# A change to a kernel

A Trainium2 kernel in raw Bass. Each change is traced through the code before it is run; then its result is given, and at the end why.

## The inputs

From the reference program:

~~~python
kernel_name = 'mk_xattn_ffn_d2_seqx_r8_2a8dde'
~~~

The reference program's inputs, by name, type and shape:

~~~text
x: float32 [2, 512, 128]
ctx_1024: float32 [2, 154, 128]
mask_BxS2_bk0: bool [2, 154]
L0_xattn_Wq: float32 [128, 128]
L0_xattn_bq: float32 [128]
L0_xattn_Wk: float32 [128, 128]
L0_xattn_bk: float32 [128]
L0_xattn_Wv: float32 [128, 128]
L0_xattn_bv: float32 [128]
L0_xattn_Wo: float32 [128, 128]
L0_xattn_bo: float32 [128]
L0_xattn_gamma: float32 [128]
L0_xattn_beta: float32 [128]
L0_ffn_wf: float32 [128, 128]
L0_ffn_uf: float32 [128, 128]
L0_ffn_bf: float32 [128]
L0_ffn_wi: float32 [128, 128]
L0_ffn_ui: float32 [128, 128]
L0_ffn_bi: float32 [128]
L0_ffn_wc: float32 [128, 128]
L0_ffn_uc: float32 [128, 128]
L0_ffn_bc: float32 [128]
L0_ffn_wo: float32 [128, 128]
L0_ffn_uo: float32 [128, 128]
L0_ffn_bo: float32 [128]
L0_ffn_in_c: float32 [128]
L1_xattn_Wq: float32 [128, 128]
L1_xattn_bq: float32 [128]
L1_xattn_Wkv: float32 [128, 256]
L1_xattn_bkv: float32 [256]
L1_xattn_Wo: float32 [128, 128]
L1_xattn_bo: float32 [128]
L1_ffn_Wg: float32 [128, 8]
L1_ffn_bg: float32 [8]
L1_ffn_W1: float32 [8, 128, 256]
L1_ffn_b1: float32 [8, 256]
L1_ffn_W2: float32 [8, 256, 128]
L1_ffn_b2: float32 [8, 128]
~~~

## The kernel

This version passes the check below. Parts that the changes do not touch are left out, as marked.

~~~python
from contextlib import ExitStack
import concourse.bass as bass
from concourse import mybir
P = 128
NB = 2
NJ = 4
T = NJ * P
TK = 154
KB = 32
TKP = P + KB
KR = TK - P
H = 16
HD = P // H
HG = 4
HQ = H // HG
GW = 32
HALVES = ((0, 9), (9, 7))
E = 8
HC = 2
BP = 64
EPS_LN = 1e-5
EPS_DEN = 1e-6
MASKED = -3e38
QK_SCALE = float(HD) ** -0.5
SLOTS = ((0, 0), (0, 1), (1, 0), (1, 1), (0, 2), (2, 0))
ROW_MASK = len(SLOTS) * HD
ROW_MAX = ROW_MASK + 1
ROWS_SCORE = ROW_MASK + 1
ROWS_ALL = ROW_MAX + 3
# ... lines 30 to 34 left out
ALU = mybir.AluOpType
ACT = mybir.ActivationFunctionType
AX = mybir.AxisListType
W_FFN = ("wf", "wi", "wc", "uf", "ui", "uc", "wo", "uo")
C_BQ0, C_BF, C_BI, C_BC, C_INC, C_BOF, C_BK1, C_BQ1, C_B1 = 0, 1, 2, 3, 4, 5, 6, 7, 8
N_COLS = C_B1 + E * HC
R_BO0, R_GAMMA, R_BETA, R_BO1, R_BG = 0, P, 2 * P, 3 * P, 4 * P
R_BK0, R_BV0, R_BV1 = R_BG + E, R_BG + E + P, R_BG + E + 2 * P
N_ROWS = R_BV1 + P
LN_X, LN_R, LN_X1, LN_X2, LN_X3 = range(5)
N_LN = 5
NJ_DVE = 2
T_NORM0, T_NORM1, T_NORM2, T_NORM3, T_TURN, T_PROJ, T_IN, T_GATE, T_PICK, T_COMB = range(10)
UNIT_PE = {1: (0, T_NORM0), 3: (0, T_NORM1), 4: (0, T_NORM2), 5: (0, T_NORM3), 7: (0, T_TURN), 9: (0, T_PROJ),
           11: (1, T_NORM0), 13: (0, T_IN), 15: (0, T_GATE), 18: (1, T_NORM1), 19: (0, T_COMB), 21: (1, T_NORM2)}
UNIT_ACT = {8: (0, T_PROJ), 13: (0, T_IN), 15: (0, T_GATE), 20: (0, T_COMB)}
UNIT_DVE = {1: (0, T_NORM0), 3: (0, T_NORM1), 4: (0, T_NORM2), 5: (0, T_NORM3), 9: (0, T_PROJ), 11: (1, T_NORM0),
            12: (0, T_IN), 15: (0, T_GATE), 16: (0, T_PICK), 18: (1, T_NORM1), 21: (1, T_NORM2)}
TAIL_PE = {1: T_TURN, 2: T_PROJ, 4: T_IN, 5: T_GATE, 7: T_COMB}
TAIL_ACT = {1: T_PROJ, 4: T_IN, 5: T_GATE, 7: T_COMB}
TAIL_DVE = {1: T_PROJ, 2: T_IN, 4: T_GATE, 5: T_PICK}
TAIL_LN = 2
LN_X3_UNIT = 10
LAG = 4
def two_blocks(nc, x, ctxt, mask, w_ctx, w_l0, w_ffn, w_l1, cols, rows, w1, w2, b2, out):
    with ExitStack() as ctx:
        def sb(name, shape, dt=F32):
            return ctx.enter_context(nc.sbuf_tensor(name, shape, dt))
        bank = [ctx.enter_context(nc.psum_tensor(f"bank{i}", [P, 512], F32)) for i in range(8)]
        def sem(name):
            return ctx.enter_context(nc.semaphore(name))
# ... lines 66 to 86 left out
        ident = sb("ident", [P, P])
        ident_b = sb("ident_b", [P, P], BF16)
        ones_b = sb("ones_b", [3, T], BF16)
        exp_warm = sb("exp_warm", [1, 1])
# ... lines 91 to 126 left out
        NPR = 2 * (HG + 1)
# ... lines 128 to 181 left out
        NCB = 3
        comb_b = w1_s[:].rearrange("p e h -> p (e h)")[:, 0:NCB * T].rearrange("p (n t) -> p n t", t=T)
        NH = NB * 3
# ... lines 185 to 206 left out
        v_ready = sem("v_ready")
        k1_ready = sem("k1_ready")
        den_ready = sem("den_ready")
        rden_ready = sem("rden_ready")
# ... lines 211 to 213 left out
        ctx_rep_ready = sem("ctx_rep_ready")
        var_ready = sem("var_ready")
        mean_ready = sem("mean_ready")
        rstd_ready = sem("rstd_ready")
        mean_rstd_ready = sem("mean_rstd_ready")
        ctx_a_mm = sem("ctx_a_mm")
# ... lines 220 to 224 left out
        v0_ready = sem("v0_ready")
        v1_ready = sem("v1_ready")
        kv0_mm = sem("kv0_mm")
        kv0_ready = sem("kv0_ready")
# ... lines 229 to 245 left out
        z_ready = sem("z_ready")
        z_ready_act = sem("z_ready_act")
        z_tr = sem("z_tr")
        z_f_ready = sem("z_f_ready")
        gates_mm = sem("gates_mm")
        gates_act = sem("gates_act")
        cell_ready = sem("cell_ready")
        uo_ready = sem("uo_ready")
        h_mm = sem("h_mm")
        h_act = sem("h_act")
        h_tr = sem("h_tr")
        x2_ready = sem("x2_ready")
        s_ready = sem("s_ready")
        s_ready_act = sem("s_ready_act")
        s_tr = sem("s_tr")
        s_f_ready = sem("s_f_ready")
        q1_mm = sem("q1_mm")
        q_parts = sem("q_parts")
        q_stacked = [sem(f"q_stacked{b}") for b in range(NB)]
        score_mm = sem("score_mm")
        max_taken = sem("max_taken")
        nm_parts = sem("nm_parts")
        nm_tr = sem("nm_tr")
        nm_f_ready = sem("nm_f_ready")
        nm_stacked = [[sem(f"nm_stacked{b}_{k}") for k in range(2)] for b in range(NB)]
        st_mm = sem("st_mm")
        prob_ready = sem("prob_ready")
        pv_mm = sem("pv_mm")
        o_ev_ready = sem("o_ev_ready")
        o_normed = sem("o_normed")
        o_turned = sem("o_turned")
        o_ready = sem("o_ready")
        o_tr = sem("o_tr")
        o_f_ready = sem("o_f_ready")
        att1_mm = sem("att1_mm")
        x2_bo_ready = sem("x2_bo_ready")
        x3_ready = sem("x3_ready")
# ... lines 283 to 309 left out
        UPB = H + HQ
        UNITS = [(hq, i) for hq in range(HQ) for i in range(HG + 1)]
        UNITS_ALL = NB * UPB
        RING = (0, 1, 6, 7)
        PV = (4, 5)
        TB = (2, 3)
        XP = ((4, 5), (2, 3))
        OUT = ((0, slice(0, NJ), XP[0][1]), (1, slice(0, NJ // 2), XP[1][1]), (1, slice(NJ // 2, NJ), XP[0][0]))
        GROUPS = [(b, k, j, g, min(3, h0 + n - g)) for b in range(NB) for k, (h0, n) in enumerate(HALVES)
                  for j in range(NJ) for g in range(h0, h0 + n, 3)]
        END = [[sum(v[:2] <= (b, k) for v in GROUPS) for k in range(2)] for b in range(NB)]
        ITEMS = []
        for n in range(END[0][0], len(GROUPS)):
            ITEMS.append(n)
            for b in range(NB):
# ... lines 325 to 328 left out
        ALONE = 7
        PER_UNIT = {u: 1 + (u % 2 if u < UPB else 0) for u in range(UNITS_ALL)}
        def items_after(u):
            lo = ALONE + sum(PER_UNIT[v] for v in range(u)) if u >= 0 else 0
            return range(lo, min(len(ITEMS), lo + (PER_UNIT[u] if u >= 0 else ALONE)))
        def bank_of(n):
            return RING[n % 4] if n < END[0][0] else TB[ITEMS.index(n) % 2]
        def pv_done(u):
            return u // (HG + 1) * 2 + (2 if u % (HG + 1) == HG else 1)
        def lo_on_pool(n, c):
            return n != NB * E - 1 and (c == 0 or n % 2 == 0 or n < E)
        def lo_counts(n):
            at = [lo_on_pool(v // HC, v % HC) for v in range(n)]
            return sum(at), n - sum(at)
        block = ctx.enter_context(nc.Block())
        @block.sync
        def _(sp):
            for b in range(NB):
                sp.dma_start(x_t[:, b], x[b].rearrange("(p j) d -> p j d", j=NJ)).then_inc(ld_x[b], 16)
            sp.dma_start(row[:], rows.partition_broadcast(P)).then_inc(ld_row, 16)
            sp.dma_start(w0_s[:], w_l0).then_inc(ld_w0, 16)
            sp.dma_start(wf_s[:], w_ffn).then_inc(ld_wf, 16)
            sp.dma_start(w3_s[:], w_l1).then_inc(ld_w3, 16)
            for p in range(3):
                sp.dma_start(b2_s[p * E:(p + 1) * E], b2).then_inc(ld_b2, 16)
            sp.dma_start(w1_s[:], w1.rearrange("e d h -> d e h")).then_inc(ld_w1, 16)
            sp.wait_ge(mask_ready, 1)
            for b in range(NB):
                sp.dma_start(q_stack[BP * b + ROW_MASK:BP * b + ROW_MASK + 1],
                             ones_b[0:1, :].rearrange("p (o t) -> p o t", o=1).broadcast_to([1, H, T]))\
                  .then_inc(q_stacked[b], 16)
                sp.dma_start(k_stack[BP * b + ROW_MAX:BP * b + ROW_MAX + 3],
                             ones_b[:, 0:TKP].rearrange("p (o t) -> p o t", o=1).broadcast_to([3, H, TKP]))\
                  .then_inc(k_stacked[b], 16)
            sp.wait_ge(k_parts, 1)
            for b in range(NB):
                for s, (_, kp) in enumerate(SLOTS):
                    sp.dma_start(k_stack[BP * b + HD * s:BP * b + HD * s + HD], k_part[:, b, kp])\
                      .then_inc(k_stacked[b], 16)
                sp.dma_start(k_stack[BP * b + ROW_MASK:BP * b + ROW_MASK + 1],
                             mask_b[0:1, b:b + 1, :].broadcast_to([1, H, TKP])).then_inc(k_stacked[b], 16)
            for b in range(NB):
                for part in range(3):
                    sp.wait_ge(q_parts, 3 * b + part + 1)
                    for s, (qp, _) in enumerate(SLOTS):
                        if qp == part:
                            sp.dma_start(q_stack[BP * b + HD * s:BP * b + HD * s + HD], q_part[:, b, qp])\
                              .then_inc(q_stacked[b], 16)
            for b in range(NB):
                for k, (h0, n) in enumerate(HALVES):
                    sp.wait_ge(nm_f_ready, 2 * b + k + 1)
                    sp.dma_start(q_stack[BP * b + ROW_MAX:BP * b + ROW_MAX + 3, h0:h0 + n], nm_f[k][:])\
                      .then_inc(nm_stacked[b][k], 16)
            for k, (b, tiles, _) in enumerate(OUT):
                sp.wait_ge(res_ready, k + 1)
                sp.dma_start(out[b].rearrange("(p j) d -> p j d", j=NJ)[:, tiles], res[:, b, tiles]).then_inc(stored, 16)
            sp.wait_ge(stored, 16 * len(OUT))
        @block.gpsimd
        def _(pool):
            steps = [0]
            def link(ins):
                steps[0] += 1
                ins.then_inc(pool_step, 1)
                pool.wait_ge(pool_step, steps[0])
            link(pool.memset(ident[:], 0.0))
            link(pool.affine_select(out=ident[:], in_=ident[:], compare_op=ALU.not_equal, fill=1.0,
                                    base=0, pattern=[[-1, P]], channel_multiplier=1))
            pool.memset(m_half[:], -0.5).then_inc(consts_ready, 1)
            pool.tensor_copy(ident_b[:], ident[:]).then_inc(consts_ready, 1)
            pool.iota(iota_u[:], pattern=[[1, E]], base=0, channel_multiplier=0).then_inc(consts_ready, 1)
            pool.wait_ge(consts_ready, 3)
            def rstd_of(n, b):
                k = n * NB + b
                pool.wait_ge(var_ready, k + 1)
                pool.tensor_tensor(rstd[:, n, b], vare[:, n, b], m_half[:], ALU.pow).then_inc(rstd_ready, 1)
                pool.wait_ge(rstd_ready, k + 1)
                pool.wait_ge(mean_ready, k + 1)
                pool.tensor_tensor(mean_rstd[:, n, b], neg_mean[:, n, b], rstd[:, n, b], ALU.mult)\
                    .then_inc(mean_rstd_ready, 1)
            def weight_lo(k):
                pool.wait_ge(w_hi, k + 1)
                w, h, lo = (w1_s, w1_h, w1_l) if k < 4 else (w2_s, w2_h, w2_l)
                s = slice(2 * (k % 4), 2 * (k % 4) + 2)
                pool.tensor_tensor(lo[:, s], w[:, s], h[:, s].bitcast(F32), ALU.subtract).then_inc(w_lo, 1)
            def add_rows(dst, src, off, b, done):
                v = row[:, off:off + P].rearrange("p (o d) -> p o d", o=1).broadcast_to([P, NJ, P])
                pool.tensor_tensor(dst[:, b], src[:, b], v, ALU.add).then_inc(done, 1)
            for b in range(NB):
                rstd_of(LN_X, b)
            pool.wait_ge(ld_row, 16)
            for b in range(NB):
                pool.wait_ge(ld_x[b], 16)
                add_rows(x_beta, x_t, R_BETA, b, x_beta_ready)
            pool.wait_ge(k1_ready, 1)
            link(pool.tensor_copy(k_part[:, :, 0], k1[:]))
            link(pool.tensor_tensor(k_r1[:], k1[:], k_part[:, :, 0], ALU.subtract))
# ... lines 425 to 430 left out
            for b in range(NB):
                rstd_of(LN_R, b)
            for b in range(NB):
                rstd_of(LN_X1, b)
            pool.wait_ge(v_pad, 1)
            for b in range(NB):
                pool.wait_ge(v1_ready, b + 1)
                bv = row[:, R_BV1:R_BV1 + P].rearrange("p (o d) -> p o d", o=1).broadcast_to([P, 2, P])
                link(pool.tensor_tensor(v_a[:, b, :, 0:HD], v1[:, b, 0].rearrange("p (h d) -> p h d", d=HD),
                                        bv[:, 0].rearrange("p (h d) -> p h d", d=HD), ALU.add))
# ... lines 441 to 451 left out
            for b in range(NB):
                rstd_of(LN_X2, b)
            for b in range(NB):
                add_rows(x2_bo, x2, R_BO1, b, x2_bo_ready)
            def rows_of(k):
                return ident[0:3 * E, k * E:(k + 1) * E].rearrange("p (e o) -> p e o", o=1)\
                    .broadcast_to([3 * E, E, P])
            link(pool.tensor_tensor(pick_e[:], rows_of(0), rows_of(1), ALU.add))
            link(pool.tensor_tensor(pick_e[:], pick_e[:], rows_of(2), ALU.add))
# ... lines 461 to 467 left out
            def hidden_lo(b, e):
                for c in range(HC):
                    if not lo_on_pool(b * E + e, c):
                        continue
                    g = (b * E + e) * HC + c
                    pool.wait_ge(hid_hi[c], b * E + e + 1)
                    if g >= NH:
                        pool.wait_ge(y_mm, (g - NH) // HC + 1)
                    pool.tensor_tensor(hid_l[:, g % NH], hid[:, g % NH], hid_h[:, g % NH].bitcast(F32),
                                       ALU.subtract).then_inc(hid_lo_pool, 1)
# ... lines 478 to 487 left out
        def _(act):
# ... lines 489 to 491 left out
            act.dma_start(mask_u[:, :, 0:TK], mask).then_inc(ld_mask, 16)
            def copy_out(src, dst, ready, n, done):
                act.wait_ge(ready, n)
                nc.scalar.activation(dst, src, ACT.Copy).then_inc(done, 1)
            def weight_hi(k):
                act.wait_ge(ld_w1 if k < 4 else ld_w2, 16)
                w, h = (w1_s, w1_h) if k < 4 else (w2_s, w2_h)
                s = slice(2 * (k % 4), 2 * (k % 4) + 2)
                nc.scalar.activation(h[:, s], w[:, s], ACT.Copy).then_inc(w_hi, 1)
            def values_out(b):
                act.wait_ge(v0_ready, b + 1)
                nc.scalar.activation(v1[:, b, 0], bank[b][:, 2 * P:3 * P], ACT.Copy)
                nc.scalar.activation(v1[:, b, 1], bank[2 + b][:, 2 * P:3 * P], ACT.Copy).then_inc(v1_ready, 1)
            def normalise(n, b, src, dst, ready, first=NJ_DVE):
                act.wait_ge(mean_rstd_ready, n * NB + b + 1)
                for j in range(first, NJ):
                    last = nc.scalar.activation(dst[:, b, j], src(b, j), ACT.Identity,
                                                bias=mean_rstd[:, n, b, j:j + 1], scale=rstd[:, n, b, j:j + 1])
                last.then_inc(ready, 1)
            def key_exp(b):
                act.wait_ge(k0_neg, b + 1)
                nc.scalar.activation(k0_e[:, b], k0_m[:, b], ACT.Exp).then_inc(k0_exp, 1)
            def query_exp(b):
                act.wait_ge(q0_mm, b + 1)
                if b == 0:
                    act.wait_ge(bq0_ready, 1)
                nc.scalar.activation(q_m[:, b], bank[6 + b][:], ACT.Relu, bias=bq0_neg[:], scale=-1.0)\
                  .then_inc(q0_neg, 1)
                act.wait_ge(q0_neg, b + 1)
                nc.scalar.activation(q_e[:, b], q_m[:, b], ACT.Exp, scale=-1.0).then_inc(q0_exp, 1)
            def denominator(b):
                act.wait_ge(kv0_ready, b + 1)
                act.wait_ge(q0_ready, b + 1)
                nc.scalar.activation(den[:, b], q0[:, b], ACT.Identity, bias=eps_den[:],
                                     scale=kv0[:, b, P:P + 1]).then_inc(den_ready, 1)
# ... lines 527 to 534 left out
            nc.scalar.activation(k1[:], bank[5][:, 0:NB * TKP].rearrange("p (b k) -> p b k", b=NB), ACT.Identity,
                                 bias=col[:, C_BK1:C_BK1 + 1], scale=1.0).then_inc(k1_ready, 1)
            query_exp(0)
            key_exp(1)
# ... lines 539 to 548 left out
            act.wait_ge(r_ready, 2)
            normalise(LN_R, 1, lambda b, j: y_t[:, b, j], y_t, y_ready, 0)
            for b in range(NB):
                normalise(LN_X1, b, lambda b, j: x1[:, b, j], z_n, z_ready_act)
                if b == 0:
                    copy_out(bank[6][:], z_f[:, 0], z_tr, 1, z_f_ready)
            for b in range(NB):
                act.wait_ge(k_stacked[b], 16 * (len(SLOTS) + 2))
            for step in range(NB):
                bias = gate0 if step == 0 else gate1
                for g in range(3):
                    if step == 0 and g == 2:
                        copy_out(bank[7][:], z_f[:, 1], z_tr, 2, z_f_ready)
                    act.wait_ge(gates_mm, 3 * step + g + 1)
                    nc.scalar.activation(g_act[:, step, g], bank[3 * step + g][:], ACT.Tanh,
                                         bias=bias[:, g:g + 1], scale=1.0 if g == 2 else 0.5).then_inc(gates_act, 1)
            for b in range(NB):
                act.wait_ge(h_mm, b + 1)
                nc.scalar.activation(h_f[:, b], bank[b][:], ACT.Tanh, bias=col[:, C_BOF:C_BOF + 1],
                                     scale=1.0).then_inc(h_act, 1)
            for b in range(NB):
                normalise(LN_X2, b, lambda b, j: x2[:, b, j], s_n, s_ready_act)
                copy_out(bank[2 + b][:], s_f[:, b], s_tr, b + 1, s_f_ready)
            for k in range(4, 8):
                weight_hi(k)
            def max_out(b, k):
                n = 3 * HALVES[k][1]
                if b == 1:
                    act.wait_ge(nm_stacked[0][k], 16)
                src = bank[TB[ITEMS.index((b, k)) % 2]]
                copy_out(src[0:n, 0:T // 2].bitcast(BF16), nm_f[k][:], nm_tr, 2 * b + k + 1, nm_f_ready)
            def exps(u):
                act.wait_ge(st_mm, u + 1)
                if u >= NPR:
                    act.wait_ge(pv_mm, pv_done(u - NPR))
                nc.scalar.activation(prob[:, u % NPR], bank[RING[u % 4]][:], ACT.Exp).then_inc(prob_ready, 1)
            def group_out(m):
                b, hq = divmod(m, HQ)
                act.wait_ge(pv_mm, pv_done(b * UPB + hq * (HG + 1) + HG))
                nc.scalar.activation(o_ev[b][hq], bank[PV[m % 2]][:], ACT.Copy).then_inc(o_ev_ready, 1)
# ... lines 589 to 601 left out
            def spread_comb(n):
                b = n // E
                act.wait_ge(comb_b_mm, n + 1)
                if n >= NCB:
                    act.wait_ge(weighted, (n - NCB + 1) * HC)
                nc.scalar.activation(comb_b[:, n % NCB], bank[XP[b][1]][:], ACT.Copy).then_inc(comb_b_ready, 1)
            def hidden(n):
                b, e = divmod(n, E)
                for c in range(HC):
                    g = n * HC + c
                    act.wait_ge(h1_mm, g + 1)
                    if g >= NH:
                        act.wait_ge(y_mm, (g - NH) // HC + 1)
                        n_pool, n_dve = lo_counts(g - NH + 1)
                        act.wait_ge(hid_lo_pool, n_pool)
                        if n_dve:
                            act.wait_ge(hid_lo_dve, n_dve)
                    v = e * HC + c
                    nc.scalar.activation(hid[:, g % NH], bank[RING[g % 4]][:], ACT.Relu,
                                         bias=col[:, C_B1 + v:C_B1 + v + 1], scale=1.0).then_inc(hid_full, 1)
            def hidden_hi(n):
                g = n * HC + 1
                act.wait_ge(weighted, g + 1)
                nc.scalar.activation(hid_h[:, g % NH], hid[:, g % NH], ACT.Copy).then_inc(hid_hi[1], 1)
            act.wait_ge(q_stacked[1], 16 * (len(SLOTS) + 1))
            for u in range(-1, UNITS_ALL + LAG + 1):
                if 0 <= u < UNITS_ALL:
                    exps(u)
                if u < UNITS_ALL:
                    for i in items_after(u):
                        if isinstance(ITEMS[i], tuple):
                            max_out(*ITEMS[i])
                if u == UNITS_ALL + 2:
                    hidden(0)
                m, late = divmod(u - LAG - 1, HG + 1)
                if late == HG and m >= 0:
                    group_out(m)
                if u - UPB in UNIT_ACT:
                    tail(*UNIT_ACT[u - UPB])
            for n in range(NB * E + 1):
                if n < NB * E:
                    spread_comb(n)
                    if n > 0:
                        hidden(n)
                if TAIL_ACT.get(n) == T_COMB:
                    tail(1, T_COMB)
                if n >= 1:
                    hidden_hi(n - 1)
                if n in TAIL_ACT and TAIL_ACT[n] != T_COMB:
                    tail(1, TAIL_ACT[n])
                if n == E + 2:
                    copy_out(bank[XP[0][0]][:], y_f[:, 0], y_mm, E, y_f_ready)
            for k, (_, tiles, _) in enumerate(OUT[1:]):
                c = slice(tiles.start * P, tiles.stop * P)
                copy_out(bank[XP[1][0]][:, c], y_f[:, 1, c], y_mm, NB * E, y_f_ready)
        @block.tensor
        def _(pe):
            def transposes(dst, src, done):
                for j in range(NJ):
                    last = pe.transpose(dst[:, j * P:(j + 1) * P], src[:, j], ident[:])
                last.then_inc(done, 1)
            pe.wait_ge(ld_ctx, 32)
            pe.wait_ge(pad_ready, 1)
            for b in range(NB):
                pe.matmul(bank[b][:, 0:3 * P], ctx_t[:, b, 0:P], wc_s[:, 0:3 * P], start=True, stop=True)\
                  .then_inc(ctx_a_mm, 1)
                if b == 0:
                    pe.wait_ge(ctx_rep_ready, 1)
                pe.matmul(bank[2 + b][:, 0:3 * P], ctx_rep[:, b], wc_s[:, 0:3 * P], start=True, stop=True)\
                  .then_inc(ctx_b_mm, 1)
            pe.wait_ge(consts_ready, 3)
            for b in range(NB):
                pe.wait_ge(a_ready, b + 1)
                pe.wait_ge(a_ready_act, b + 1)
                transposes(bank[6 + b], a_n[:, b], a_tr)
                if b == 0:
                    pe.matmul(bank[5][:, 0:NB * TKP], wc_s[:, 3 * P:4 * P], ctx_t[:], start=True, stop=True)\
                      .then_inc(k1_mm, 1)
                pe.wait_ge(ld_w0, 16)
                pe.wait_ge(a_f_ready, b + 1)
                pe.matmul(bank[6 + b][:], w0_s[:, 0:P], a_f[:, b], start=True, stop=True).then_inc(q0_mm, 1)
                pe.wait_ge(k0_ready, b + 1)
                pe.wait_ge(v0_ready, b + 1)
                if b == 1:
                    pe.wait_ge(k1_ready, 1)
                o = bank[4 + b][:, 0:P + 1]
                pe.matmul(o, k0[:, b, 0], v0[:, b, 0], start=True, stop=False)
                pe.matmul(o, k0[0:KR, b, 1], v0[0:KR, b, 1], start=False, stop=True).then_inc(kv0_mm, 1)
            def numerator(b):
                pe.wait_ge(kv0_ready, b + 1)
                pe.wait_ge(q0_ready, b + 1)
                pe.matmul(bank[6 + b][:], kv0[:, b, 0:P], q0[:, b], start=True, stop=True).then_inc(num_mm, 1)
            def project(b):
                pe.wait_ge(u_ready, b + 1)
                for j in range(NJ):
                    last = pe.matmul(bank[4 + b][:, j * P:(j + 1) * P], u_f[:, b, j * P:(j + 1) * P],
                                     w0_s[:, P:2 * P], start=True, stop=True)
                last.then_inc(att0_mm, 1)
            numerator(0)
            numerator(1)
            project(0)
            pe.wait_ge(v1_ready, NB)
            pe.wait_ge(ld_wf, 16)
            pe.wait_ge(ld_col, 16)
            for g in range(3):
                last = pe.matmul(bank[1][:, g:g + 1], wf_s[:, (3 + g) * P:(4 + g) * P], col[:, C_INC:C_INC + 1],
                                 start=True, stop=True)
            last.then_inc(gate_c_mm, 1)
            project(1)
            pe.wait_ge(gate_c_ready, 1)
            pe.wait_ge(z_ready, 1)
            pe.wait_ge(z_ready_act, 1)
            transposes(bank[6], z_n[:, 0], z_tr)
            for step in range(NB):
                pe.wait_ge(z_f_ready, step + 1)
                for g in range(3):
                    mm = pe.matmul(bank[3 * step + g][:], wf_s[:, g * P:(g + 1) * P], z_f[:, step],
                                   start=True, stop=step == 0)
                    if step == 0:
                        mm.then_inc(gates_mm, 1)
                        if g == 1:
                            pe.wait_ge(z_ready, 2)
                            pe.wait_ge(z_ready_act, 2)
                            transposes(bank[7], z_n[:, 1], z_tr)
            for b in range(NB):
                pe.wait_ge(gates_act, b + 1)
                pe.matmul(bank[b][:], wf_s[:, 6 * P:7 * P], z_f[:, b], start=True, stop=False)
            pe.wait_ge(cell_ready, 1)
            for g in range(3):
                pe.matmul(bank[3 + g][:], wf_s[:, (3 + g) * P:(4 + g) * P], cell[:, 0], start=False, stop=True)\
                  .then_inc(gates_mm, 1)
            pe.wait_ge(uo_ready, 1)
            pe.wait_ge(cell_ready, 2)
            for b in range(NB):
                pe.matmul(bank[b][:], uo_half[:], cell[:, 1], start=False, stop=True).then_inc(h_mm, 1)
            for b in range(NB):
                pe.wait_ge(h_act, b + 1)
                for j in range(NJ):
                    last = pe.transpose(bank[6 + b][:, j * P:(j + 1) * P], h_f[:, b, j * P:(j + 1) * P], ident[:])
                last.then_inc(h_tr, 1)
            pe.wait_ge(gates_act, 6)
            pe.wait_ge(ld_w3, 16)
            for b in range(NB):
                pe.wait_ge(s_ready, b + 1)
                pe.wait_ge(s_ready_act, b + 1)
                transposes(bank[2 + b], s_n[:, b], s_tr)
                pe.wait_ge(s_f_ready, b + 1)
                pe.matmul(bank[4 + b][:], w3_s[:, 0:P], s_f[:, b], start=True, stop=True).then_inc(q1_mm, 1)
            def scores(n):
                b, _, j, h0, nh = GROUPS[n]
                for i in range(nh):
                    last = pe.matmul(bank[bank_of(n)][:, i * TK:(i + 1) * TK],
                                     q_stack[BP * b:BP * b + ROWS_SCORE, h0 + i, j * P:(j + 1) * P],
                                     k_stack[BP * b:BP * b + ROWS_SCORE, h0 + i, 0:TK], start=True, stop=True)
                last.then_inc(score_mm, 1)
            def max_turn(b, k):
                pe.wait_ge(nm_parts, 2 * b + k + 1)
                nm_ps = bank[TB[ITEMS.index((b, k)) % 2]][0:3 * HALVES[k][1], 0:T // 2].bitcast(BF16)
                for j in range(NJ):
                    last = pe.transpose(nm_ps[:, j * P:(j + 1) * P], nm_part[k][:, b, j], ident_b[:])
                last.then_inc(nm_tr, 1)
            def item(i):
                if i >= 2:
                    before = ITEMS[i - 2]
                    if isinstance(before, tuple):
                        pe.wait_ge(nm_f_ready, 2 * before[0] + before[1] + 1)
                    else:
                        pe.wait_ge(max_taken, before + 1)
                it = ITEMS[i]
                if isinstance(it, tuple):
                    max_turn(*it)
                else:
                    if it == END[0][1]:
                        pe.wait_ge(q_stacked[1], 16 * (len(SLOTS) + 1))
                        pe.wait_ge(k_stacked[1], 16 * (len(SLOTS) + 2))
                    scores(it)
            def st(u):
                b, n = divmod(u, UPB)
                hq, i = UNITS[n]
                pe.wait_ge(nm_stacked[b][0], 16)
                if hq * HG + (i if i < HG else HG - 1) >= HALVES[1][0]:
                    pe.wait_ge(nm_stacked[b][1], 16)
                if u < 4:
                    pe.wait_ge(max_taken, END[0][0])
                else:
                    pe.wait_ge(prob_ready, u - 3)
                o = bank[RING[u % 4]]
                if i < HG:
                    last = pe.matmul(o[:], k_stack[BP * b:BP * b + ROWS_ALL, hq * HG + i, 0:P],
                                     q_stack[BP * b:BP * b + ROWS_ALL, hq * HG + i], start=True, stop=True)
                else:
                    for g in range(HG):
                        last = pe.matmul(o[KB * g:KB * g + KB], k_stack[BP * b:BP * b + ROWS_ALL, hq * HG + g, P:TKP],
                                         q_stack[BP * b:BP * b + ROWS_ALL, hq * HG + g], start=True, stop=True)
                last.then_inc(st_mm, 1)
            def pv(u):
# ... lines 798 to 804 left out
                if i == HG - 1:
                    if m == 0:
                        pe.wait_ge(v_ready, 1)
                        pe.wait_ge(q_parts, 3 * NB)
                    if m >= 2:
                        pe.wait_ge(o_ev_ready, m - 1)
                    for g in range(HG):
                        last = pe.matmul(o[GW * g:GW * g + GW], v_a[:, b, hq * HG + g], prob[:, (u - i + g) % NPR],
                                         start=True, stop=False)
                else:
                    last = pe.matmul(o[:], v_b[:, b, hq], prob[:, u % NPR], start=False, stop=True)
                last.then_inc(pv_mm, 1)
            def tail(b, piece):
                first, second = (bank[i] for i in TB)
                if piece <= T_NORM3:
# ... lines 820 to 823 left out
                    if b == 0 and hq == 0:
                        pe.wait_ge(max_taken, len(GROUPS))
                    if b == 0 and hq == 1:
                        pe.wait_ge(nm_f_ready, 2 * NB)
# ... lines 828 to 836 left out
                elif piece == T_PROJ:
                    pe.wait_ge(o_f_ready, b + 1)
                    for j in range(NJ):
                        last = pe.matmul(second[:, j * P:(j + 1) * P], o_f[:, b, j * P:(j + 1) * P],
                                         w3_s[:, P:2 * P], start=True, stop=True)
                    last.then_inc(att1_mm, 1)
                elif piece == T_IN:
# ... lines 844 to 846 left out
                elif piece == T_GATE:
                    pe.wait_ge(e_f_ready, b + 1)
                    for j in range(NJ):
                        last = pe.matmul(second[:, j * E:(j + 1) * E], e_f[:, b, j * P:(j + 1) * P],
                                         w3_s[:, 2 * P:2 * P + E], start=True, stop=True)
                    last.then_inc(logit_mm, 1)
                elif piece == T_COMB:
# ... lines 854 to 856 left out
                    for j in range(NJ):
                        last = pe.transpose(comb_ps[:, j * P:(j + 1) * P], comb_part[:, b, j], ident_b[:])
                    last.then_inc(comb_tr, 1)
            def comb_spread(n):
                b, e = divmod(n, E)
                if e == 0:
                    pe.wait_ge(comb_f_ready, b + 1)
                    pe.wait_ge(o_ev_ready, NB * HQ)
                else:
                    pe.wait_ge(comb_b_ready, n)
                pe.matmul(bank[XP[b][1]][:], pick_e[:, e], comb_f[:, b], start=True, stop=True)\
                  .then_inc(comb_b_mm, 1)
            def up(n):
# ... lines 870 to 872 left out
                for c in range(HC):
# ... lines 874 to 880 left out
                    wh, wl = w1_h[:, e, c * P:(c + 1) * P], w1_l[:, e, c * P:(c + 1) * P]
                    pe.matmul(o, wh, e_h[:, b], start=True, stop=False)
                    pe.matmul(o, wh, e_l[:, b], start=False, stop=False)
                    pe.matmul(o, wl, e_h[:, b], start=False, stop=True).then_inc(h1_mm, 1)
            def down(n):
                b, e = divmod(n, E)
# ... lines 887 to 891 left out
                for c in range(HC):
                    g = n * HC + c
                    pe.wait_ge(hid_hi[c], n + 1)
                    n_pool, n_dve = lo_counts(g + 1)
                    pe.wait_ge(hid_lo_pool, n_pool)
                    if n_dve:
                        pe.wait_ge(hid_lo_dve, n_dve)
                    hh, hl = hid_h[:, g % NH], hid_l[:, g % NH]
                    pe.matmul(y, w2_h[:, e, c], hh, start=False, stop=False)
                    pe.matmul(y, w2_l[:, e, c], hh, start=False, stop=False)
                    last = pe.matmul(y, w2_h[:, e, c], hl, start=False, stop=e == E - 1 and c == HC - 1)
                last.then_inc(y_mm, 1)
            def y_turn(k):
                b, tiles, to = OUT[k]
                pe.wait_ge(y_f_ready, k + 1)
                for j in range(tiles.start, tiles.stop):
                    last = pe.transpose(bank[to][:, j * P:(j + 1) * P], y_f[:, b, j * P:(j + 1) * P], ident[:])
                last.then_inc(y_tr, 1)
            pe.wait_ge(q_stacked[0], 16 * (len(SLOTS) + 1))
            pe.wait_ge(k_stacked[0], 16 * (len(SLOTS) + 2))
            pe.wait_ge(x2_ready, NB)
            for n in range(END[0][0]):
                if n >= 4:
                    pe.wait_ge(max_taken, n - 3)
                scores(n)
            for u in range(-1, UNITS_ALL + LAG):
                if 0 <= u < UNITS_ALL:
                    st(u)
                if u == UNITS_ALL + 2:
                    up(0)
                if u >= LAG:
                    pv(u - LAG)
                if u < UNITS_ALL:
                    for i in items_after(u):
                        item(i)
                if u - UPB in UNIT_PE:
                    tail(*UNIT_PE[u - UPB])
            up(1)
            tail(1, T_NORM3)
            pe.wait_ge(w_lo, 8)
            comb_spread(0)
            for n in range(NB * E + 2):
                if 2 <= n < NB * E:
                    up(n)
# ... lines 936 to 946 left out
        def _(dve):
            steps = [0]
            def link(ins):
                steps[0] += 1
                ins.then_inc(dve_step, 1)
                dve.wait_ge(dve_step, steps[0])
            def ln_stats(n, b, src):
                for j in range(NJ):
                    last = dve.bn_stats(stats[:, n, b, j], src[:, j])
                link(last)
                for j in range(NJ):
                    last = dve.bn_aggr(mv[:, n, b, j], stats[:, n, b, j])
                link(last)
                dve.tensor_scalar(vare[:, n, b], mv[:, n, b, :, 1], EPS_LN, None, ALU.add).then_inc(var_ready, 1)
                dve.tensor_scalar(neg_mean[:, n, b], mv[:, n, b, :, 0], -1.0, None, ALU.mult).then_inc(mean_ready, 1)
            def ln_apply(n, b, src, dst, tiles=NJ):
                dve.wait_ge(rstd_ready, n * NB + b + 1)
                for j in range(tiles):
                    last = dve.scalar_tensor_tensor(out=dst[:, b, j], in0=src[:, b, j], scalar=mv[:, n, b, j, 0:1],
                                                    in1=rstd[:, n, b, j:j + 1].broadcast_to([P, P]),
                                                    op0=ALU.subtract, op1=ALU.mult)
                return last
            def by_tile(ap):
                return ap.rearrange("p (j d) -> p j d", j=NJ)
# ... lines 971 to 996 left out
            def keys_values(b):
                dve.wait_ge(ctx_a_mm, b + 1)
                dve.tensor_tensor(k0_b[:, b, 0], bank[b][:, 0:P], row[:, R_BK0:R_BK0 + P], ALU.add)
                dve.wait_ge(ctx_b_mm, b + 1)
                link(dve.tensor_tensor(k0_b[:, b, 1], bank[2 + b][:, 0:P], row[:, R_BK0:R_BK0 + P], ALU.add))
                dve.tensor_scalar(k0_m[:, b], k0_b[:, b], 0.0, None, ALU.min).then_inc(k0_neg, 1)
                dve.tensor_tensor(v0[:, b, 0, 0:P], bank[b][:, P:2 * P], row[:, R_BV0:R_BV0 + P], ALU.add)
                dve.tensor_tensor(v0[:, b, 1, 0:P], bank[2 + b][:, P:2 * P], row[:, R_BV0:R_BV0 + P],
                                  ALU.add).then_inc(v0_ready, 1)
            def keys_phi(b):
                dve.wait_ge(k0_exp, b + 1)
                dve.scalar_tensor_tensor(out=k0[:, b], in0=k0_b[:, b], scalar=1.0, in1=k0_e[:, b],
                                         op0=ALU.add, op1=ALU.max).then_inc(k0_ready, 1)
            def state(b):
                dve.wait_ge(kv0_mm, b + 1)
                dve.tensor_copy(kv0[:, b], bank[4 + b][:, 0:P + 1]).then_inc(kv0_ready, 1)
            def queries_phi(b):
                dve.wait_ge(q0_exp, b + 1)
                dve.scalar_tensor_tensor(out=q0[:, b], in0=bank[6 + b][:], scalar=bq0_1[:], in1=q_e[:, b],
                                         op0=ALU.add, op1=ALU.max).then_inc(q0_ready, 1)
            def reciprocal(b):
                dve.wait_ge(den_ready, b + 1)
                dve.reciprocal(rden[:, b], den[:, b]).then_inc(rden_ready, 1)
            def quotient(b):
                dve.wait_ge(rden_ready, b + 1)
                dve.wait_ge(num_mm, b + 1)
                dve.tensor_tensor(u_f[:, b], bank[6 + b][:], rden[:, b], ALU.mult).then_inc(u_ready, 1)
# ... lines 1024 to 1037 left out
            def residual(b):
                dve.wait_ge(att0_mm, b + 1)
                dve.wait_ge(a_bo_ready, b + 1)
                dve.tensor_tensor(y_t[:, b], by_tile(bank[4 + b][:]), y_t[:, b], ALU.add).then_inc(r_ready, 1)
                dve.wait_ge(r_ready, b + 1)
                ln_stats(LN_R, b, y_t[:, b])
            residual(0)
            dve.wait_ge(gate_c_mm, 1)
# ... lines 1046 to 1051 left out
            residual(1)
            gamma = row[:, R_GAMMA:R_GAMMA + P].rearrange("p (o d) -> p o d", o=1).broadcast_to([P, NJ, P])
            for j in range(NJ):
                last = dve.scalar_tensor_tensor(out=r_t[:, 0, j], in0=y_t[:, 0, j],
                                                scalar=mv[:, LN_R, 0, j, 0:1], in1=gamma[:, j],
                                                op0=ALU.subtract, op1=ALU.mult)
            link(last)
            dve.wait_ge(rstd_ready, LN_R * NB + 1)
            dve.wait_ge(x_beta_ready, 1)
            for j in range(NJ):
                last = dve.scalar_tensor_tensor(out=x1[:, 0, j], in0=r_t[:, 0, j],
                                                scalar=rstd[:, LN_R, 0, j:j + 1], in1=x_beta[:, 0, j],
                                                op0=ALU.mult, op1=ALU.add)
            link(last)
            ln_stats(LN_X1, 0, x1[:, 0])
            dve.wait_ge(y_ready, 1)
            link(dve.tensor_tensor(r_t[:, 1], y_t[:, 1], gamma, ALU.mult))
            dve.wait_ge(x_beta_ready, 2)
            link(dve.tensor_tensor(x1[:, 1], r_t[:, 1], x_beta[:, 1], ALU.add))
            ln_stats(LN_X1, 1, x1[:, 1])
            for b in range(NB):
                ln_apply(LN_X1, b, x1, z_n, NJ_DVE).then_inc(z_ready, 1)
            for step in range(NB):
                dve.wait_ge(gates_act, 3 * step + 1)
                if step == 0:
                    dve.tensor_scalar(g_f[:, 0], g_act[:, 0, 0], 1.0, c0_half[:], ALU.add, ALU.mult)
                else:
                    dve.scalar_tensor_tensor(out=g_f[:, 1], in0=g_act[:, 1, 0], scalar=1.0, in1=cell[:, 0],
                                             op0=ALU.add, op1=ALU.mult)
                dve.wait_ge(gates_act, 3 * step + 3)
                link(dve.scalar_tensor_tensor(out=g_i[:, step], in0=g_act[:, step, 1], scalar=1.0,
                                              in1=g_act[:, step, 2], op0=ALU.add, op1=ALU.mult))
                dve.scalar_tensor_tensor(out=cell[:, step], in0=g_i[:, step], scalar=0.5 if step == 0 else 1.0,
                                         in1=g_f[:, step], op0=ALU.mult, op1=ALU.add).then_inc(cell_ready, 1)
                dve.wait_ge(cell_ready, step + 1)
            for b in range(NB):
                dve.wait_ge(h_tr, b + 1)
                dve.tensor_tensor(x2[:, b], by_tile(bank[6 + b][:]), x1[:, b], ALU.add).then_inc(x2_ready, 1)
                dve.wait_ge(x2_ready, b + 1)
                ln_stats(LN_X2, b, x2[:, b])
            for b in range(NB):
                ln_apply(LN_X2, b, x2, s_n, NJ_DVE).then_inc(s_ready, 1)
            for b in range(NB):
                dve.wait_ge(q1_mm, b + 1)
                link(dve.tensor_scalar(q1[:, b], bank[4 + b][:], col[:, C_BQ1:C_BQ1 + 1], QK_SCALE, ALU.add,
                                       ALU.mult))
                dve.tensor_copy(q_part[:, b, 0], q1[:, b]).then_inc(q_parts, 1)
                dve.wait_ge(q_parts, 3 * b + 1)
                link(dve.tensor_tensor(q_r1[:, b], q1[:, b], q_part[:, b, 0], ALU.subtract))
                dve.tensor_copy(q_part[:, b, 1], q_r1[:, b]).then_inc(q_parts, 1)
                dve.wait_ge(q_parts, 3 * b + 2)
                dve.tensor_tensor(q_part[:, b, 2], q_r1[:, b], q_part[:, b, 1], ALU.subtract).then_inc(q_parts, 1)
            def maximum(n):
                b, k, j, h0, nh = GROUPS[n]
                dve.wait_ge(score_mm, n + 1)
                src = bank[bank_of(n)][:, 0:nh * TK]
                dve.tensor_reduce(nmax[:, b, j, h0:h0 + nh], src.rearrange("p (h k) -> p h k", k=TK),
                                  AX.X, ALU.max, negate=True).then_inc(max_taken, 1)
                if n + 1 == END[b][k]:
                    h0, nh = HALVES[k]
# ... lines 1112 to 1117 left out
            def tail(b, piece):
                first, second = (bank[i] for i in TB)
                if piece <= T_NORM3:
# ... lines 1121 to 1125 left out
                    dve.tensor_tensor(o_t[:, b, :, f].rearrange("p j (g d) -> p j g d", d=HD),
                                      view[:, :, 0:HD].rearrange("p (j g) d -> p j g d", j=NJ),
                                      rsum[:, b, hq].rearrange("p (j g o) -> p j g o", j=NJ, o=1)
                                      .broadcast_to([P, NJ, HG, HD]), ALU.mult).then_inc(o_normed, 1)
                    if piece == T_NORM3:
                        dve.wait_ge(o_normed, (b + 1) * HQ)
# ... lines 1132 to 1160 left out
                    def pick(k):
                        return top_f[:, b, :, k:k + 1].broadcast_to([P, NJ, E])
                    def weight(k):
                        return w_top[:, b, k].rearrange("p (j o) -> p j o", o=1).broadcast_to([P, NJ, E])
# ... lines 1165 to 1178 left out
            def hidden(n):
                for c in range(HC):
                    g = n * HC + c
                    h = hid[:, g % NH]
                    dve.wait_ge(hid_full, g + 1)
                    dve.wait_ge(comb_b_ready, n + 1)
                    dve.tensor_tensor(h, h, comb_b[:, n % NCB], ALU.mult).then_inc(weighted, 1)
                    if c == 0:
                        dve.wait_ge(weighted, g + 1)
                        dve.tensor_copy(hid_h[:, g % NH], h).then_inc(hid_hi[0], 1)
            def hidden_lo(n):
                for c in range(HC):
                    if not lo_on_pool(n, c):
                        g = n * HC + c
                        dve.wait_ge(hid_hi[c], n + 1)
                        dve.tensor_tensor(hid_l[:, g % NH], hid[:, g % NH], hid_h[:, g % NH].bitcast(F32),
                                          ALU.subtract).then_inc(hid_lo_dve, 1)
            def finish(k):
                b, tiles, to = OUT[k]
                dve.wait_ge(y_tr, k + 1)
                dve.tensor_tensor(res[:, b, tiles], by_tile(bank[to][:])[:, tiles], x3[:, b, tiles], ALU.add)\
                   .then_inc(res_ready, 1)
# ... lines 1201 to 1222 left out
def kernel(**inputs):
# ... lines 1224 to 1227 left out
    def by_feature(m):
        return m.reshape(m.shape[:-1] + (H, HD)).swapaxes(-1, -2).reshape(m.shape)
# ... lines 1230 to 1250 left out
    for name, v in laid.items():
        v = np.ascontiguousarray(v)
        arrays[f"in_{name}"] = v
        args.append(nc.dram_tensor(f"in_{name}", v.shape, mybir.dt.from_np(v.dtype), kind="ExternalInput").ap())
    args.append(nc.dram_tensor("out_x", (NB, T, P), F32, kind="ExternalOutput").ap())
# ... lines 1256 to 1259 left out
~~~

## The check

Each version is built for the chip and then run in the instruction-level simulator with its race detector on. The run must end, and the outputs must be finite and agree with the reference within bounds. A version can fail by a data race, a semaphore race, a deadlock, NaN or inf, wrong values, a read of memory that it has not written, or a refusal by the build. The simulator fills memory that was never written with NaN and refuses most reads of bytes that still belong to an earlier tile. The race detector takes semaphore waits and drains, with what follows from them, as order. Queue order serves between TensorE's matmuls and transposes, except in the row-tile case below; on another engine it does not order a compute instruction's write after an earlier compute instruction's read, whatever the distance. It also counts as data races, when nothing orders them, two engines on one PSUM bank and 32-partition quadrant, reads included; two matmuls from different row tiles of one tiling mode into one bank and quadrant; and two Pool instructions in which different Q7 cores both read or both write the same 16 partitions, the cores being counted from each operand's start partition. A wait on an engine's compute instruction covers its earlier compute instructions. Most reads of SBUF or PSUM bytes last written under another tensor's name are refused, padding included.

## Change 1, to the kernel above

~~~diff
--- before.py
+++ after.py
@@ -660,6 +660,10 @@
                 for j in range(NJ):
                     last = pe.transpose(dst[:, j * P:(j + 1) * P], src[:, j], ident[:])
                 last.then_inc(done, 1)
+            def stream(n, to):
+                rhs = ident_b[:].rearrange("p (o d) -> p o d", o=1).broadcast_to([P, NJ, P])
+                for _ in range(n):
+                    pe.matmul(bank[to][:].rearrange("p (j d) -> p j d", j=NJ), ident_b[:], rhs, start=True, stop=True)
             pe.wait_ge(ld_ctx, 32)
             pe.wait_ge(pad_ready, 1)
             for b in range(NB):
@@ -677,6 +681,11 @@
                 if b == 0:
                     pe.matmul(bank[5][:, 0:NB * TKP], wc_s[:, 3 * P:4 * P], ctx_t[:], start=True, stop=True)\
                       .then_inc(k1_mm, 1)
+                if b == 0:
+                    stream(4, 4)
+                else:
+                    pe.wait_ge(k1_ready, 1)
+                    stream(3, 5)
                 pe.wait_ge(ld_w0, 16)
                 pe.wait_ge(a_f_ready, b + 1)
                 pe.matmul(bank[6 + b][:], w0_s[:, 0:P], a_f[:, b], start=True, stop=True).then_inc(q0_mm, 1)
@@ -698,6 +707,8 @@
                                      w0_s[:, P:2 * P], start=True, stop=True)
                 last.then_inc(att0_mm, 1)
             numerator(0)
+            pe.wait_ge(v1_ready, 1)
+            stream(5, 2)
             numerator(1)
             project(0)
             pe.wait_ge(v1_ready, NB)
@@ -708,7 +719,17 @@
                                  start=True, stop=True)
             last.then_inc(gate_c_mm, 1)
             project(1)
+            stream(5, 3)
+            for k in (1, 2):
+                pe.wait_ge(var_ready, LN_R * NB + k)
+                stream(6, 3)
+            pe.wait_ge(rstd_ready, LN_R * NB + 2)
+            stream(6, 3)
+            pe.wait_ge(var_ready, LN_X1 * NB + 1)
+            stream(6, 3)
             pe.wait_ge(gate_c_ready, 1)
+            pe.wait_ge(rstd_ready, LN_X1 * NB + 1)
+            stream(3, 3)
             pe.wait_ge(z_ready, 1)
             pe.wait_ge(z_ready_act, 1)
             transposes(bank[6], z_n[:, 0], z_tr)
@@ -731,6 +752,10 @@
                 pe.matmul(bank[3 + g][:], wf_s[:, (3 + g) * P:(4 + g) * P], cell[:, 0], start=False, stop=True)\
                   .then_inc(gates_mm, 1)
             pe.wait_ge(uo_ready, 1)
+            pe.wait_ge(gates_act, 4)
+            stream(4, 7)
+            pe.wait_ge(gates_act, 6)
+            stream(5, 7)
             pe.wait_ge(cell_ready, 2)
             for b in range(NB):
                 pe.matmul(bank[b][:], uo_half[:], cell[:, 1], start=False, stop=True).then_inc(h_mm, 1)
@@ -741,10 +766,16 @@
                 last.then_inc(h_tr, 1)
             pe.wait_ge(gates_act, 6)
             pe.wait_ge(ld_w3, 16)
+            stream(3, 4)
+            pe.wait_ge(x2_ready, 1)
+            stream(5, 4)
+            pe.wait_ge(var_ready, LN_X2 * NB + 1)
+            stream(5, 4)
             for b in range(NB):
                 pe.wait_ge(s_ready, b + 1)
                 pe.wait_ge(s_ready_act, b + 1)
                 transposes(bank[2 + b], s_n[:, b], s_tr)
+                stream(2, 4 + b)
                 pe.wait_ge(s_f_ready, b + 1)
                 pe.matmul(bank[4 + b][:], w3_s[:, 0:P], s_f[:, b], start=True, stop=True).then_inc(q1_mm, 1)
             def scores(n):
@@ -907,6 +938,12 @@
                 for j in range(tiles.start, tiles.stop):
                     last = pe.transpose(bank[to][:, j * P:(j + 1) * P], y_f[:, b, j * P:(j + 1) * P], ident[:])
                 last.then_inc(y_tr, 1)
+            for k in range(1, 3 * NB):
+                pe.wait_ge(q_parts, k)
+                stream(4, 0)
+            for k in range(2, len(SLOTS) + 1):
+                pe.wait_ge(q_stacked[0], 16 * k)
+                stream(6, 0)
             pe.wait_ge(q_stacked[0], 16 * (len(SLOTS) + 1))
             pe.wait_ge(k_stacked[0], 16 * (len(SLOTS) + 2))
             pe.wait_ge(x2_ready, NB)
@@ -914,6 +951,9 @@
                 if n >= 4:
                     pe.wait_ge(max_taken, n - 3)
                 scores(n)
+                if n == 0:
+                    pe.wait_ge(q_parts, 3 * NB)
+                stream(1, 5)
             for u in range(-1, UNITS_ALL + LAG):
                 if 0 <= u < UNITS_ALL:
                     st(u)
~~~

### Trace

1. The hunks, in order.
 - New helper `stream(n, to)`: n matmuls of `ident_b` against a broadcast of `ident_b`, over all of `bank[to]`, with no increment.
 - Context loop: `stream(4, 4)` at b=0; a wait on `k1_ready` 1 and `stream(3, 5)` at b=1.
 - After `numerator(0)`: a wait on `v1_ready` 1 and `stream(5, 2)`.
 - After `project(1)`: streams to bank 3 between waits on `var_ready` and `rstd_ready`.
 - After `uo_ready`: waits on `gates_act` 4 and 6, with streams to bank 7.
 - After `ld_w3`: streams to bank 4 between waits on `x2_ready` and `var_ready`; `stream(2, 4 + b)` in the loop.
 - Before the scores: waits on `q_parts` 1 to 5 with streams to bank 0; waits on `q_stacked[0]` at 16*k, k = 2 to 6, with streams to bank 0.
 - Scores loop: a wait on `q_parts` 6 at n=0, and `stream(1, 5)` on each trip.

2. Is the helper's operand legal and written? `ident_b` is [128, 128] bf16, written by Pool's `tensor_copy(ident_b[:], ident[:])`, which counts in `consts_ready`. The first stream stands after `pe.wait_ge(consts_ready, 3)`. The moving operand is [128, 4, 128] with a zero step in the middle, 512 columns; the output is 512 fp32, one 2 KiB bank. The stationary operand is 128 by 128, so the full array is used. bf16 inputs with fp32 output into PSUM fit the Trainium skill's PSUM page. Nothing in the helper itself stands out.

3. Do banks 4 and 5 in the context loop hold live data? At b=0 bank 4 has no earlier printed user; the later `kv0` matmul there begins with `start=True`. At b=1 bank 5 holds `k1`'s product, read by ACT's activation that increments `k1_ready`, and PE now waits for that before streaming. Could the earlier wait block? ACT issues the `k1` activation ahead of `query_exp(0)`, the first consumer of `q0_mm`. PE has already issued `k1_mm` and q0 for b=0. ACT lines 527 to 534 are left out, but nothing printed makes them need the second `q0_mm`. Closed on the printed lines.

4. Bank 2 after `numerator(0)`: its readers are DVE `keys_values(0)`, ending in the `v0_ready` increment, and ACT `values_out(0)`. `values_out(0)` waits for `v0_ready` 1 and increments `v1_ready` after reading banks 0 and 2. So `v1_ready` 1 covers both engines. `v1_ready` has only ACT increments, in order. The place of `values_out` in ACT's queue is left out. Its printed needs are `v0_ready` and ACT's preceding work, none of which is shown to need `num_mm` 2.

5. Bank 3 after `project(1)`: `pe.wait_ge(v1_ready, NB)` precedes it and covers `values_out(1)` and `keys_values(1)`. The waits are `var_ready` 3 and 4, `rstd_ready` 4, `var_ready` 5, and `rstd_ready` 5. DVE reaches `var_ready` 4 in `residual(1)`, which needs `att0_mm` 2, already issued by `project(1)`. `var_ready` 5 needs `r_t`, rstd 3 and `x_beta`; Pool's `rstd_of(LN_X1, 0)` then gives `rstd_ready` 5. Each semaphore has one incrementing engine, in program order. None of these waits needs a later PE instruction, so no cycle appears.

6. Bank 7: its last reader is ACT's copy to `z_f[:, 1]`, which gives `z_f_ready` 2, and PE waited for that at step 1. `gates_act` 4 needs `gates_mm` 4, already issued with bank 3. Does a stream clear the open group in banks 0 and 1, begun with `stop=False`? The PSUM page limits a first matmul's clear to its own bank, so the groups in banks 0 and 1 keep their bits.

7. Banks 4 and 5 before q1: banks 3 to 5 were read by ACT up to `gates_act` 6, waited for just above. `x2_ready` 1 needs `h_tr` 1, issued. `var_ready` at 3*2+1 = 7 is `ln_stats(LN_X2, 0)`. At b=1 the stream goes to bank 5 while DVE may read bank 4 for q1 of b=0: different banks, so no collision.

8. Bank 0 before the scores: ACT's tanh read is covered by `h_act`. `q_parts` has DVE increments only, so values 1 to 5 each name one increment. In the scores loop, bank 5's reader is DVE's q1 for b=1, ahead of `q_parts` 6, and PE waits for 6 at n=0 before `stream(1, 5)`. END[0][0] is 4*3 = 12 groups, so 12 streams go to bank 5, and none to the RING banks 0, 1, 6, 7.

9. What meets the waits on `q_stacked[0]`? The increments come from DMAs issued by SP, each `.then_inc(q_stacked[b], 16)`. One DMA writes the ones row, after `mask_ready`. Then, for `q_parts` 1, slots 0, 1 and 4 have `qp == 0`: three DMAs in a row with no wait between. Then slots 2 and 3 (qp 1), and slot 5 (qp 2). The total is 7*16 = 112, which is the old wait `16 * (len(SLOTS) + 1)`.

10. The new waits are at 32, 48, 64, 80 and 96. At 32, are the two contributing DMAs fixed? SP never waits on `q_stacked`, so nothing orders the ones DMA and the slot DMAs at their ends. The first three slot DMAs are in flight together. The DMA page of the Trainium skill says completion is not FIFO per issuing engine, and that with two DMAs sharing a semaphore an intermediate multiple of 16 can be reached through the later DMA's partial increments. So 32 may be met by ones plus slot 0, by ones plus slot 1, by slots 0 and 1, or by a mixture of single engine increments. The same holds at 48 and, with the later parts, at 64 to 96.

11. Does the lack of a data dependency save it? The streams read only `ident_b` and write bank 0, so no stale value enters. The check, however, names a wait that different increments can meet as a failure in itself. The printed older waits on shared DMA counts go to a full total: 112 for `q_stacked`, 16 * 8 = 128 for `k_stacked`, 48 for `stored`. The new ones are strictly partial.

12. Weighing: the bank uses, the operand and the waits on compute engines close on printed lines. Values should stay right, and no new deadlock shows. The left-out ACT and DVE lines leave a small doubt about waits in steps 3 and 4. The partial waits `pe.wait_ge(q_stacked[0], 16 * k)` on a semaphore raised by several unordered DMAs exist on every schedule. The forecast is a semaphore race, met first at the wait for 32.

Verdict before the run: it fails with a semaphore race (chance of passing: 7 in 100).

### Result

The version failed with a semaphore race.

~~~text
SemaphoreRace: PE (I-1024) waits for semaphore $178 q_stacked0 >= 32, which can be met by SP (I-83) (incremented it to 32) and also by SP (I-90) (incremented it to 112): on hardware the wait may pass after either.
~~~

## Trying a fix

Step 10 found this fault: PE's wait for `q_stacked0 >= 32` is met by I-83 or I-90, both SP DMAs. The added `pe.wait_ge(q_stacked[0], 16 * k)` must go for every k; the streams need no slot, and the wait for 112 remains.

~~~diff
--- before.py
+++ after.py
@@ -943,5 +943,4 @@
                 stream(4, 0)
             for k in range(2, len(SLOTS) + 1):
-                pe.wait_ge(q_stacked[0], 16 * k)
                 stream(6, 0)
             pe.wait_ge(q_stacked[0], 16 * (len(SLOTS) + 1))
~~~

The only partial waits on `q_stacked[0]` go; the wait for 16 * 7 = 112 counts all seven DMAs. The 30 matmuls still fill the gap, now paced by the queue alone. They read `ident_b` and write bank 0, whose tanh reader is covered by `h_act`. The main risk is a data race that the first message hid: left-out readers of banks 2 to 5, or full-height streams before 49-row scores in bank 0. The `kv0` pair already mixes such heights, so passing is likely. Chance of passing: 90 in 100.

The patched version passed the check.

The pass bears out that the partial waits were the fault, and shows no hidden bank race; it was not run on a chip. The patch cures the fault. It gives up the pacing of the 30 bank 0 matmuls by the landing DMAs. "must go for every k" is too strong: the waits could stay if each DMA raised a semaphore of its own instead of the shared `.then_inc(q_stacked[b], 16)`.

## Why change 1 failed

An increment that a wait does not count but that could help to meet it is safe only when it is ordered after the wait or after the increments that the wait counted. For the wait for 32 the last slot DMA is neither: SP issues it once `q_parts` is 3, without waiting for PE or for the earlier DMAs to land, and PE reaches the wait for 32 only after `q_parts` is 5. The DMA page of the Trainium skill gives the ground: completion is not FIFO per issuing engine. Before the change, PE waited only for the full total.

A chip would likely not be harmed (not run): between the partial waits only `stream(6, 0)` is issued, and the full wait still stood before the scores.

The trace in hindsight. The forecast was right, by the real cause. Steps 9 and 10 decided it and hold.

Step 10 falls short of the reported pair. Its named examples for 32 are the ones row and slots 0 and 1, and it brings in "the later parts" only at 64 to 96. The message has the increment to 112, in SP's order likely slot 5, meeting the wait for 32.

Steps 3 and 4 rested on left-out ACT lines. The patched version keeps those streams and passes, which settles their doubts and the bank and deadlock questions of steps 5 to 8 under the check.

To carry over. When a change adds waits on a semaphore that several DMAs raise, check that each wait asks for the full total of all that may be in flight, unless each increment beyond its count is ordered after the wait or after the increments that it counts; otherwise a partial count names no particular DMA, even if they were issued in order from one queue.
